# A change to a kernel

A Trainium2 kernel in raw Bass. Each change is traced through the code before it is run; then its result is given, and at the end why.

## The inputs

From the reference program:

~~~python
kernel_name = 'mk_gnn_resnorm_d2_gnn_r8_989f23'
~~~

The reference program's inputs, by name, type and shape:

~~~text
x: float32 [12500, 64]
src: int32 [400000]
dst: int32 [400000]
edge_attr_64: float32 [400000, 64]
L0_gnn_W1_l: float32 [64, 64]
L0_gnn_b1_l: float32 [64]
L0_gnn_W1_r: float32 [64, 64]
L0_gnn_W2_l: float32 [64, 64]
L0_gnn_b2_l: float32 [64]
L0_gnn_W2_r: float32 [64, 64]
L1_gnn_Wq: float32 [64, 64]
L1_gnn_bq: float32 [64]
L1_gnn_Wk: float32 [64, 64]
L1_gnn_bk: float32 [64]
L1_gnn_We: float32 [64, 64]
L1_gnn_be: float32 [64]
L1_gnn_Wv: float32 [64, 64]
L1_gnn_bv: float32 [64]
~~~

## The kernel

This version passes the check below. Parts that the changes do not touch are left out, as marked.

~~~python
from contextlib import ExitStack
import numpy as np
import concourse.bass as bass
from concourse import mybir
F32 = mybir.dt.float32
BF16 = mybir.dt.bfloat16
F16 = mybir.dt.float16
I32 = mybir.dt.int32
ALU = mybir.AluOpType
ACT = mybir.ActivationFunctionType
AX = mybir.AxisListType.X
ENG = mybir.EngineType
P = 128
D = 64
HEADS = 4
HD = D // HEADS
K = 5
SLOTS = 5
SPLIT = 3
ROW = SPLIT * D
PAIRS = -(-K // 2)
# ... lines 22 to 28 stand in the diff
W = 10
NUMBERS = 4
PARTS = ((0, 3), (3, 5))
EPS = 1e-5
def program(nc, x, edges, dst, W1l, b1, W1r, W2l, b2, W2r, Wq, bq, Wk, bk, We, be, Wv, bv, edge_attr, out):
    N = x.shape[0]
    E = dst.shape[0]
    NB = -(-N // P)
    FULL = N // P
    REST = N - FULL * P
    GE = P * K
    G = E // GE
    TURNS = G // SLOTS
    BIG = TURNS // SUBS
# ... lines 43 to 60 left out
    with ExitStack() as ctx:
        def sb(name, shape, dt):
            return ctx.enter_context(nc.sbuf_tensor(name, shape, dt))
# ... lines 64 to 70 left out
        node_q = sb("node_q", [P, NB, ROW], BF16)
# ... lines 72 to 75 left out
        kv = sb("kv", [P, SLOTS, K, 2 * D], F32)
        kv_space = kv[:].rearrange("p u k f -> p (u k f)")
        sum_rows = kv_space[:, 0:(SLOTS + 1) * K * (D + 1)].rearrange("p (u k f) -> p u k f", u=SLOTS + 1, k=K)
        tiles_a, tiles_b = ((end - first) * EE_A for first, end in PARTS)
        sums_space = node_q[:].rearrange("p b f -> p (b f)").bitcast(F32)
        at = EE_A * 2 * PAIRS * D
        attr = sums_space[:, 0:at].rearrange("p (i f) -> p i f", i=EE_A)
        edge_space = sb("edge_space", [P, max(tiles_b, SLOTS) * K * D], F32)
        ee_out = (sums_space[:, at:at + tiles_a * K * D].rearrange("p (i f) -> p i f", i=tiles_a),
                  edge_space[:, 0:tiles_b * K * D].rearrange("p (i f) -> p i f", i=tiles_b))
        at += tiles_a * K * D
        counts = sums_space[:, at:at + NB * ROWS].rearrange("p (b r) -> p b r", b=NB)
        many = sums_space[:, at:at + NB * W]
        many16 = sums_space[:, at + NB * W:at + 3 * NB * W // 2].bitcast(F16)
        assert at + NB * ROWS <= NB * ROW // 2
# ... lines 91 to 100 stand in the diff
        def as_hots(tile, first):
            return tile[:, first:first + K * P].rearrange("p (k n) -> p k n", k=K)
        early, late = hot[:].rearrange("p u k n -> p (u k n)").bitcast(F32), message[:].rearrange("p u k d -> p (u k d)")
        sum_hot = (as_hots(early, 0), as_hots(early, K * P), as_hots(late, 0), as_hots(late, K * P))
        sum_hot_x = as_hots(kv_space, (SLOTS + 1) * K * (D + 1))
        assert (SLOTS + 1) * K * (D + 1) + K * P <= SLOTS * K * 2 * D
        place_hot = early[:, 2 * K * P:].bitcast(BF16).rearrange("p (k n) -> p k n", k=K)
        between = sb("between", [P, K * NB * W // 2], F32)
        pair_hot = between[:].bitcast(BF16).rearrange("p (k n) -> p k n", k=K)
        row_hots = (as_hots(between, 0), as_hots(between, K * P))
        spare_at = [2 * K * P]
        def spare(count, dt=F32):
            spare_at[0] += count
            assert spare_at[0] <= SLOTS * K * D
# ... lines 115 to 122 left out
        at = EE_A * 2 * PAIRS * D + tiles_a * K * D + NB * ROWS
        window = sums_space[:, at:at + 2 * GC].rearrange("p (m g) -> p m g", m=2)
        assert at + 2 * GC <= NB * ROW // 2
        after_h = node_h[:].rearrange("p b f -> p (b f)")
        hot32 = after_h[:, 0:SLOTS * K * P].rearrange("p (u k n) -> p u k n", u=SLOTS, k=K)
        at = SLOTS * K * P
        hot32_x = after_h[:, at:at + K * P].rearrange("p (k n) -> p k n", k=K)
        at += K * P
        hot_x = after_h[:, at:at + K * P // 2].bitcast(BF16).rearrange("p (k n) -> p k n", k=K)
        at += K * P // 2
        hotT_x = after_h[:, at:at + K * P // 2].bitcast(BF16).rearrange("p (k n) -> p k n", k=K)
        at += K * P // 2
# ... lines 135 to 140 stand in the diff
        assert 2 * D == P and CH * 5 * D <= K * NB * W // 2
        total = sb("total", [P, 2, CH], F32)
        raw_queries = message[:].rearrange("p u k d -> p (u k d)")[:, 0:3 * CH * D].rearrange("p (a i f) -> p a i f", a=3, i=CH)
        assert 3 * CH <= SLOTS * K
        var = sb("var", [P, NB], F32)
        std = sb("std", [P, NB], F32)
        ident = sb("ident", [P, P], F32)
        ident16 = sb("ident16", [P, P], BF16)
        iota = sb("iota", [P, P], BF16)
        base = sb("base", [P, NB], F32)
        assert 10 * D <= CH * 2 * D
        w_in = stage[0:D].rearrange("p i f -> p (i f)")[:, 0:10 * D].rearrange("p (w f) -> p w f", w=10)
        w1 = sb("w1", [P, D], F32)
        w2 = sb("w2", [P, D], F32)
# ... lines 155 to 159 left out
        ones16 = sb("ones16", [P, P], BF16)
        unused = sb("unused", [P, 1], F32)
        zero = sb("zero", [P, 1], F32)
        zeros16 = sb("zeros16", [P, K * D], BF16)
# ... lines 164 to 169 left out
        at = 3 * (G + 1)
        irow = later[:, at:at + 4 * G].bitcast(I32).rearrange("p (m g) -> p m g", m=4)
        at += 4 * G
        before = later[:, at:at + G + 1].bitcast(I32)
# ... lines 174 to 183 left out
        assert at + 2 * GC <= NB * 2 * D
        table = sb("table", [1, G + 8], I32)
        tables = attention_space[0:1].bitcast(I32)
        sum_table, counted_table = tables[:, 0:GS + 8], tables[:, GS + 8:GS + 8 + GC]
        assert GS + 8 + GC <= K * P // 2 + K * D
        ps_sum = psum("ps_sum", [P, 512])
        ps_t = psum("ps_t", [P, 1024])
        ps_e = psum("ps_e", [P, 512])
        ps_hot32 = psum("ps_hot32", [P, 512])
# ... lines 193 to 201 stand in the diff
        ps_windows = (ps_kv[:, 0:SUBS * (D + 1)].rearrange("p (s f) -> p s f", s=SUBS),
                      ps_kv[:, 512:512 + SUBS * (D + 1)].rearrange("p (s f) -> p s f", s=SUBS))
        numbers = ps_t[:, 512:1024].bitcast(F16)[:, 0:NB * W]
# ... lines 205 to 213 stand in the diff
        def halves_of(banks):
            return [(first, end, bank[:, 0:(end - first) * P]) for (first, end), bank in zip(HALVES, banks)]
        one_banks = (halves_of((ps_t[:, 0:512], ps_sum[:])), halves_of((ps_kv[:, 0:512], ps_kv[:, 512:1024])))
        one_products = (ps_q, ps_e)
        turned_rows = (stageT, stage)
        two_banks = (ps_t[:, 0:512], ps_t[:, 512:1024], ps_sum[:])
        two_order = []
        for c in range(-1, CHUNKS + 1):
            two_order += [("normed", c - 1, half) for half in range(2) if 0 <= c - 1]
            two_order += [("rows", c + 1, half) for half in range(2) if c + 1 < CHUNKS]
        def two_use(kind, c, half):
            at = two_order.index((kind, c, half))
            first, end = HALVES[half]
# ... lines 227 to 246 left out
        def hold(engine):
            engine.nop(nofuse=True)
        class Pass:
            def __init__(self, name):
                self.got = [sem(f"{name}_got{u}") for u in range(SLOTS)]
                self.hot = sem(f"{name}_hot")
                self.summed = sem(f"{name}_summed")
                self.step = sem(f"{name}_step")
                self.added = sem(f"{name}_added")
                if name != "att":
                    self.x_hot, self.x_summed, self.x_added = (sem(f"{name}_x_{n}") for n in ("hot", "summed", "added"))
                    self.pair_hot, self.counted, self.copied = (sem(f"{name}_{n}") for n in ("pair_hot", "counted", "copied"))
                    self.rows, self.row_hot, self.row_summed = (sem(f"{name}_{n}") for n in ("rows", "row_hot", "row_summed"))
                    self.o_got, self.o_hot, self.o_summed, self.o_added, self.o_step = (
                        sem(f"{name}_o_{n}") for n in ("got", "hot", "summed", "added", "step"))
                    self.number = sem(f"{name}_number")
                else:
                    self.ee = [sem(f"att_ee{i}") for i in range(len(PARTS))]
                    self.hot_t = sem("att_hot_t")
                    self.hot_c = sem("att_hot_c")
                    self.query = sem("att_query")
                    self.scored = sem("att_scored")
                    self.clipped = sem("att_clipped")
                    self.weight = sem("att_weight")
                    self.message = sem("att_message")
        class Stage:
            def __init__(self, name, layer=False, table=False, norm=False):
# ... lines 274 to 278 left out
                if norm:
                    self.totalled, self.spread = sem(f"{name}_totalled"), sem(f"{name}_spread")
                    self.centred, self.squared = sem(f"{name}_centred"), sem(f"{name}_squared")
                    self.var, self.std, self.rooted = sem(f"{name}_var"), sem(f"{name}_std"), sem(f"{name}_rooted")
                    self.normed = sem(f"{name}_normed")
                self.stored = sem(f"{name}_stored")
        class Extra:
            def __init__(self):
                self.hot, self.hot_t, self.hot_c = sem("x_hot"), sem("x_hot_t"), sem("x_hot_c")
                self.query = sem("x_query")
                self.hot32, self.summed, self.added = sem("x_hot32"), sem("x_summed"), sem("x_added")
        sum_x, sum_h, att, extra = Pass("sx"), Pass("sh"), Pass("att"), Extra()
# ... lines 291 to 301 left out
        def counted_words(engine, turn, n):
            _, words = nc.values_load_multi_w_load_instructions(
                counted_table[0:1, bass.ds(turn, n)],
                engines=[engine], min_val=0, max_val=2**31 - 1,
                skip_runtime_bounds_check_because="any word is one of the table's, which are not negative")
            return [((w >> 15) & 127, (w >> 8) & 127, (w >> 1) & 127, w & 1) for w in words]
        def sum_words(engine, turn, ahead, n):
            _, words = nc.values_load_multi_w_load_instructions(
                sum_table[0:1, bass.ds(turn * SUM_SLOTS + (BEHIND + 1 - ahead), n)],
                engines=[engine], min_val=0, max_val=2**31 - 1,
                skip_runtime_bounds_check_because="any word is one of the table's, which are not negative")
# ... lines 313 to 319 stand in the diff
        tiles_at = {}
        for s in range(SUBS):
            for k in range(K):
                tiles_at.setdefault(3 * s + (1 if k < 2 else 2), []).append((s, k))
        copied_at = {3 * s + 4: s for s in range(SUBS)}
        beyond_at = {3 * s + SLOTS: s for s in range(SUBS)}
# ... lines 326 to 328 left out
        def block_at(b):
            return nc.s_assert_within(
                b, 0, NB - 1, skip_runtime_bounds_check_because="blocks come from destinations below N, by the table")
        def over_features(a):
            return a.rearrange("p (i o) -> p i o", o=1).to_broadcast([P, CH, D])
        @block.sync
        def _(sp):
# ... lines 336 to 347 left out
            def store_rows(d, view, tile, parts):
                with sp.Fori(0, CHUNKS) as c:
                    sp.wait_ge(d.ready, c * parts + parts)
                    sp.dma_start(view[:, bass.ds(c * CH, CH), :], tile[:, bass.ds(c * CH, CH), :]).then_inc(d.stored, 16)
            def load_sources(part, ring, landed, slots, first_group):
                sp.wait_ge(ids_in, 16 * landed)
                first, end = PARTS[part]
                sp.dma_start(src_ids[:, first * slots:end * slots, :],
                             edges_v[:, bass.ds(ring * (SUBS * slots) + (first_group + first * slots), (end - first) * slots), 0:K]).then_inc(ids_in, 16)
            def load_destinations(first, count):
                sp.dma_start(dst_ids[:, bass.ds(first * K, count * K)].rearrange("p (g k) -> p g k", g=count),
                             edges_v[:, bass.ds(first, count), K:2 * K]).then_inc(dst_in, 16)
            def load_edges(ring):
                load_destinations(ring * SUM_RING + GC, SUM_RING)
                load_destinations(ring * SUBS, SUBS)
                sp.dma_start(counted_src[:, bass.ds(ring * (SUBS * K), SUBS * K)].rearrange("p (g k) -> p g k", g=SUBS),
                             edges_v[:, bass.ds(ring * SUBS, SUBS), 0:K]).then_inc(dst_in, 16)
            def load_attr(e, per):
                sp.dma_start(attr[:, 0:per, 0:K * D], attr_v[:, bass.ds(e, per), :]).then_inc(attr_in, 16)
            def feed_sums(p, phase, first_e, per):
                def refill(j, T, ring, rings, following, sources):
# ... lines 369 to 372 left out
                    for part, (_, end) in enumerate(PARTS):
                        if j + 1 == end:
                            sp.wait_ge(p.summed, (T * SUBS + end) * SUM_SLOTS + FREE)
# ... lines 376 to 386 left out
                if not phase:
                    sp.wait_ge(dst_in, 16 * 3 * BIG)
                    sp.dma_start(dst_ids[:, G * K:].rearrange("p (g k) -> p g k", g=AHEAD), edges_v[:, 0:AHEAD, K:2 * K]).then_inc(dst_in, 16)
# ... lines 390 to 395 left out
            def feed_attention(p):
                sp.wait_ge(ee_stored, 16 * 2 * BIG * len(PARTS))
                def products(t):
                    for part, (first, end) in enumerate(PARTS):
                        sp.wait_ge(p.message, t * SLOTS + end)
                        sp.dma_start(ee_in[:, first:end].rearrange("p u k f -> p u (k f)"),
                                     ee_v[:, bass.ds(t * SLOTS + first, end - first), :]).then_inc(p.ee[part], 16)
# ... lines 403 to 425 left out
            with sp.Fori(0, CHUNKS - 1) as c:
                sp.wait_ge(d_end.normed, c + 1)
                sp.dma_start(out_full[:, bass.ds(c * CH, CH), :], node_x[:, bass.ds(c * CH, CH), D:2 * D]).then_inc(d_end.stored, 16)
            sp.wait_ge(d_end.normed, CHUNKS)
            sp.dma_start(out_full[:, (CHUNKS - 1) * CH:FULL, :], node_x[:, (CHUNKS - 1) * CH:FULL, D:2 * D]).then_inc(d_end.stored, 16)
# ... lines 431 to 433 left out
        def _(pool):
# ... lines 435 to 485 left out
            def scale(c, d):
                pool.wait_ge(d.rooted, c + 1)
                z = node_x[:, c * CH:(c + 1) * CH, D:2 * D]
                nc.gpsimd.tensor_tensor(z, z, over_features(std[:, c * CH:(c + 1) * CH]), ALU.mult).then_inc(d.normed, 1)
# ... lines 490 to 514 left out
        def _(pe):
# ... lines 516 to 525 left out
            nc.tensor.matmul(ps_e[:, 0:2 * GC], srow[:, 0, 0:P], window_row.rearrange("p m g -> p (m g)"), start=True, stop=True).then_inc(windows_spread, 1)
# ... lines 527 to 531 left out
            def turn_attr(i, e, landed):
                pe.wait_ge(attr_in, landed)
                pe.wait_ge(ee_copied, e + 1)
                for pair in range(PAIRS):
                    tp = nc.tensor.transpose(ps_t[:, pair * P:(pair + 1) * P], attr[:, i, pair * P:(pair + 1) * P], ident[:])
                tp.then_inc(ee_turned, 1)
# ... lines 538 to 544 left out
            def sum_pairs(p, phase, first_e, per, nodes, width, rows_there, there):
# ... lines 546 to 581 left out
                with pe.Fori(0, BIG) as T:
                    for j in range(SUBS):
                        t = T * SUBS + j
                        words = sum_words(ENG.PE, t, 0, SUM_SLOTS)
                        for u in range(SUM_SLOTS):
                            at = j * SUM_SLOTS + u
                            before, first, more = words[u]
                            g = t * SUM_SLOTS + u
                            pe.wait_ge(p.got[at % SLOTS], (T * (SUM_RING // SLOTS) + at // SLOTS) * (16 * K) + 16 * K)
                            pe.wait_ge(p.hot, g + (1 if at % 2 else 2))
# ... lines 592 to 612 left out
            def turn_blocks(nodes, c, first, end, bank, done, columns_of=slice(None)):
                for i in range(first, end):
                    tp = nc.tensor.transpose(bank[:, (i - first) * P:(i - first + 1) * P], nodes[:, c * CH + i, columns_of], ident[:])
                tp.then_inc(done, 1)
            def layer_one(d):
                def turn(c):
                    pe.wait_ge(d.meant, c + 1)
                    for half, (first, end, bank) in enumerate(one_banks[c % 2]):
                        if c >= 2:
                            pe.wait_ge(d.copied, 2 * (c - 2) + half + 1)
                        turn_blocks(node_x, c, first, end, bank, d.turned)
# ... lines 624 to 636 left out
            def layer_two(d, kvq):
                def turn(kind, c):
                    if kind == "rows":
                        pe.wait_ge(d.meant, c + 1)
                    else:
                        pe.wait_ge(d.normed, c + 1)
                    for half, (first, end) in enumerate(HALVES):
                        at, bank = two_use(kind, c, half)
                        if at >= 3:
                            pe.wait_ge(d.copied, at - 2)
                        if kind == "rows":
                            turn_blocks(node_h, c, first, end, bank, d.turned)
                        else:
                            turn_blocks(node_x, c, first, end, bank[0:D], d.turned, slice(D, 2 * D))
# ... lines 651 to 668 left out
                turn("rows", 0)
                for c in range(CHUNKS):
                    multiply(c)
                    if c > 0:
                        turn("normed", c - 1)
                    if c + 1 < CHUNKS:
                        turn("rows", c + 1)
                    if c > 0:
# ... lines 677 to 687 stand in the diff
                    for s in range(SPLIT):
# ... lines 689 to 711 stand in the diff
                nc.tensor.matmul(ps_query[u][:, 0:1], ones16[:], zeros16[:, 0:1], start=False, stop=True).then_inc(p.query, 1)
            def extra_sums(x, word, u):
                before, first, more = word
# ... lines 715 to 738 stand in the diff
            sum_pairs(sum_x, 0, 0, EE_A, node_x1, D + 1, x_in, 32)
            layer_one(d_one)
            sum_pairs(sum_h, 1, EE_A * TURNS, EE_B, node_h, D, d_one.ready, CHUNKS)
            layer_two(d_two, d_kvq)
            attend(att, extra)
        @block.scalar
        def _(act):
# ... lines 746 to 748 left out
            nc.scalar.dma_start(irow, span_dram.rearrange("m q r -> m (q r)").rearrange("(o m) g -> o m g", o=1)).then_inc(span_landed, 16)
# ... lines 750 to 755 left out
            def layer_one(d):
                for c in range(CHUNKS):
                    for half, (first, end, bank) in enumerate(one_banks[c % 2]):
                        act.wait_ge(d.turned, 2 * c + half + 1)
                        copy_turned(bank, turned_rows[c % 2], first, end).then_inc(d.copied, 1)
            def square(c, d, into):
                act.wait_ge(d.centred, c + 1)
                nc.scalar.activation(into, node_x[:, c * CH:(c + 1) * CH, D:2 * D], ACT.Square).then_inc(d.squared, 1)
            def root(c, d):
                act.wait_ge(d.var, c + 1)
                nc.scalar.activation(std[:, c * CH:(c + 1) * CH], var[:, c * CH:(c + 1) * CH], ACT.Sqrt).then_inc(d.std, 1)
            def layer_two(d, kvq):
                def copy_part(kind, c):
                    for half, (first, end) in enumerate(HALVES):
                        at, bank = two_use(kind, c, half)
                        act.wait_ge(d.turned, at + 1)
                        if kind == "rows":
                            copy_turned(bank, stageT, first, end).then_inc(d.copied, 1)
                        else:
                            copy_turned(bank[0:D], stage_rows[0:D], first, end).then_inc(d.copied, 1)
# ... lines 776 to 793 left out
            def edge_tiles(p, first_e, per, parts_before):
# ... lines 795 to 801 left out
                def copy_tile(e):
                    act.wait_ge(ee_turned, e + 1)
                    act.wait_ge(ee_made, e + 1)
                    nc.scalar.copy(attrT[:], ps_t[:, 0:PAIRS * P].rearrange("p (i j) -> p i j", i=PAIRS)).then_inc(ee_copied, 1)
# ... lines 806 to 809 left out
                with act.Fori(0, BIG) as T:
                    for part, (first, end) in enumerate(PARTS):
# ... lines 812 to 825 left out
                        nc.scalar.dma_start(ee_v[:, bass.ds(first_e + T * (SUBS * per) + first * per, (end - first) * per), :],
                                            ee_out[part][:, 0:(end - first) * per, :]).then_inc(ee_stored, 16)
                        act.wait_ge(ee_stored, parts * 16)
            edge_tiles(sum_x, 0, EE_A, 0)
            layer_one(d_one)
            edge_tiles(sum_h, EE_A * TURNS, EE_B, BIG * len(PARTS))
            nc.scalar.activation(unused[:], zero[:], ACT.Sqrt)
# ... lines 833 to 847 stand in the diff
                        n = before + j
                        act.wait_ge(x.query, n + 1)
                        hold(act)
# ... lines 851 to 872 stand in the diff
                if c > 0:
                    root(c - 1, d_end)
            root(CHUNKS - 1, d_end)
        @block.vector
        def _(dve):
            v = nc.vector
            class Steps:
                def __init__(self, s, base=0):
                    self.s, self.base, self.n = s, base, 0
                def link(self, ins):
                    ins.then_inc(self.s, 1)
                    self.n += 1
# ... lines 885 to 890 stand in the diff
            v.engine_nop().then_inc(extra.query, 1)
            for p in (sum_x, sum_h):
                for _ in range(FREE):
                    v.engine_nop().then_inc(p.summed, 1)
                for _ in range(K):
                    v.engine_nop().then_inc(p.counted, 1)
                for one in (p.copied, p.rows, p.o_added):
                    v.engine_nop().then_inc(one, 1)
            for _ in range(SLOTS - 1):
                v.engine_nop().then_inc(att.message, 1)
# ... lines 901 to 922 left out
            v.tensor_tensor(span[:, 1, :], span[:, 1, :], span[:, 4, :], ALU.bitwise_or).then_inc(span_ready, 1)
# ... lines 924 to 938 left out
            v.engine_nop().then_inc(w_ready, 1)
# ... lines 940 to 952 left out
            v.tensor_copy(window_row[:, 0, :], irow[:, 2, 0:GC]).then_inc(windows_ready, 1)
# ... lines 954 to 957 left out
            v.tensor_tensor(sum_table[:, BEHIND + 1:GS + BEHIND + 1], before_s[:, 0:GS], irow[:, 1, GC:G], ALU.bitwise_or)
            st.link(v.tensor_single_scalar(crow_i[:, 1, :], irow[:, 2, 0:GC], 7, ALU.arith_shift_right))
            v.tensor_copy(crow[:, 2, 0:GC], crow_i[:, 1, :])
            st.link(v.tensor_copy(crow[:, 0, 0:GC], irow[:, 3, 0:GC]))
            v.tensor_scalar(crow[:, 3, 0:GC], crow[:, 2, 0:GC], 1.0, float(NB - 1), ALU.add, ALU.min)
            st.link(v.tensor_tensor_scan(crow[:, 1, 1:GC + 1], srow[:, 0, 0:GC], crow[:, 0, 0:GC], 0.0, ALU.mult, ALU.add))
            st.link(v.scalar_tensor_tensor(crow[:, 4, 0:GC], crow[:, 1, 0:GC], float(1 << 15), crow[:, 0, 0:GC], ALU.mult, ALU.add))
            st.link(v.scalar_tensor_tensor(crow[:, 5, 0:GC], crow[:, 3, 0:GC], float(1 << 8), crow[:, 4, 0:GC], ALU.mult, ALU.add))
            st.link(v.scalar_tensor_tensor(crow[:, 6, 0:GC], crow[:, 2, 0:GC], 2.0, crow[:, 5, 0:GC], ALU.mult, ALU.add))
            v.tensor_copy(counted_table[:, 0:GC], crow[:, 6, 0:GC])
            dve.wait_ge(windows_spread, 1)
            v.tensor_copy(window, ps_e[:, 0:2 * GC].rearrange("p (m g) -> p m g", m=2)).then_inc(table_ready, 1)
            dve.wait_ge(table_ready, 1)
            def attention_table():
# ... lines 972 to 979 stand in the diff
                                       ALU.subtract, ALU.is_equal).then_inc(ready, 1)
            def add_rows(b, sums, nodes, count_edges):
                if count_edges:
                    v.tensor_tensor(degree[:, bass.ds(b, 1)], degree[:, bass.ds(b, 1)], sums[:, D:D + 1], ALU.add)
                return v.tensor_tensor(nodes[:, bass.ds(b, 1), 0:D], nodes[:, bass.ds(b, 1), 0:D],
                                       sums[:, 0:D].rearrange("p (o f) -> p o f", o=1), ALU.add)
            def sum_one_hots(g, b, into, ready):
                v.scalar_tensor_tensor(into, dst_ids[:, bass.ds((g + GC) * K, K)].rearrange("p (k o) -> p k o", o=1).to_broadcast([P, K, P]),
                                       base[:, bass.ds(b, 1)], sum_columns.rearrange("p (o n) -> p o n", o=1).to_broadcast([P, K, P]),
                                       ALU.subtract, ALU.is_equal).then_inc(ready, 1)
            def ring_numbers(p, T):
                s = Steps(p.number, T * NUMBERS)
                edges = bass.ds(T * (SUBS * K), SUBS * K)
# ... lines 993 to 1010 left out
            def beyond_window(p, T, s, nodes, count_edges):
                skipped, _, _, some = counted_words(ENG.DVE, T * SUBS + s, 1)[0]
                with dve.If(some):
                    v.tensor_scalar(outside[:, 0, :], pair[:, s * K:(s + 1) * K], 4096.0, -1e6, ALU.is_lt, ALU.mult).then_inc(p.o_step, 1)
                    dve.wait_ge(p.o_step, skipped * 2 + 1)
                    v.tensor_tensor(outside[:, 1, :], outside[:, 0, :], dst_ids[:, bass.ds(T * (SUBS * K) + s * K, K)], ALU.add).then_inc(p.o_step, 1)
# ... lines 1017 to 1027 left out
            def add_windows(p, T, words, last_words, nodes, count_edges):
# ... lines 1029 to 1036 left out
                for g, word in zip(range(SUM_RING - BEHIND, SUM_RING), last_words):
                    dve.wait_ge(p.summed, T * SUM_RING + (g + FREE + 1))
# ... lines 1039 to 1046 left out
            def further(p, word, g, nodes, count_edges):
                before, first, more = word
# ... lines 1049 to 1057 left out
            def add_two(p, words, at, n, nodes, count_edges):
                add_rows(block_at(words[0][1]), ps_main[at % 4], nodes, count_edges).then_inc(p.added, 1)
                dve.wait_ge(p.added, n)
                return add_rows(block_at(words[1][1]), ps_main[at % 4 + 1], nodes, count_edges)
            def sum_ring(p, T, nodes, count_edges):
                ring_numbers(p, T)
                for j in range(SUBS):
                    t = T * SUBS + j
                    words = sum_words(ENG.DVE, t, BEHIND + 1, SUM_SLOTS + 2 * BEHIND + 1)
                    for u in range(SUM_SLOTS):
                        at = j * SUM_SLOTS + u
                        g = t * SUM_SLOTS + u
                        if at >= BEHIND:
                            dve.wait_ge(p.summed, g + (FREE + 1 - BEHIND))
# ... lines 1072 to 1075 left out
                        if at % 2:
                            dve.wait_ge(p.hot, g + 1)
# ... lines 1078 to 1082 left out
            def sum_pairs(p, nodes, count_edges, destinations_follow):
# ... lines 1084 to 1100 left out
                words = sum_words(ENG.DVE, TURNS, BEHIND, BEHIND)
                dve.wait_ge(p.hot, GS + BEHIND)
                add_two(p, words, 2, GS // 2 + 1, nodes, count_edges).then_inc(p.added, 1)
                dve.wait_ge(p.added, GS // 2 + 2)
            def mean(c, d, nodes):
                sums = nodes[:, c * CH:(c + 1) * CH, 0:D]
                v.tensor_tensor(sums, sums, over_features(degree[:, c * CH:(c + 1) * CH]), ALU.mult).then_inc(d.meant, 1)
            def centre(c, d):
# ... lines 1109 to 1111 left out
                v.scalar_tensor_tensor(z, over_features(total[:, c % 2]), -1.0 / D, z, ALU.mult, ALU.add).then_inc(d.centred, 1)
            def variance(c, d, squared):
# ... lines 1114 to 1117 left out
                v.tensor_scalar(of, of, 1.0 / D, EPS, ALU.mult, ALU.add).then_inc(d.var, 1)
# ... lines 1119 to 1131 left out
            for c in range(CHUNKS):
                h = node_h[:, c * CH:(c + 1) * CH, D:2 * D]
                dve.wait_ge(d_one.product, c + 1)
                v.tensor_tensor(h, products_in(one_products[c % 2]), bias[:, 0:1, :].to_broadcast([P, CH, D]), ALU.add).then_inc(d_one.read, 1)
# ... lines 1136 to 1141 left out
            def queries(c):
                if c >= 2:
                    dve.wait_ge(split_done, c - 1)
                for i, (first, count, part) in enumerate(kvq_parts):
                    dve.wait_ge(d_kvq.ready, len(kvq_parts) * c + i + 1)
                    read = v.tensor_scalar_mul(raw_queries[:, c % 2, first:first + count, :],
                                               part[:, 0:count * 3 * D].rearrange("p (i f) -> p i f", i=count)[:, :, 2 * D:], HD ** -0.5)
                read.then_inc(d_kvq.read, 1)
            mean(0, d_two, node_h)
            mean(1, d_two, node_h)
            for c in range(CHUNKS):
                z = node_x[:, c * CH:(c + 1) * CH, D:2 * D]
                dve.wait_ge(d_two.product, c + 1)
                v.tensor_tensor(z, z, products_in(ps_q), ALU.add).then_inc(d_two.read, 1)
# ... lines 1156 to 1160 left out
                inverse_root(c, d_two)
                if c > 0:
                    queries(c - 1)
            queries(CHUNKS - 1)
            st.link(v.tensor_copy(columns, iota[:]))
            dve.wait_ge(split_done, CHUNKS)
# ... lines 1167 to 1172 stand in the diff
                s.link(v.tensor_tensor(kq, kv[:, u, :, 0:D], ps_query[u][:, 0:K * D].rearrange("p (k f) -> p k f", k=K), ALU.mult))
                v.tensor_tensor(kqe, ee_in[:, u], kq, ALU.mult).then_inc(p.scored, 1)
                dve.wait_ge(p.scored, g + 2)
                s.link(v.tensor_reduce(score[:], kqe.rearrange("p k (h f) -> p (k h) f", h=HEADS), AX, ALU.add))
                v.tensor_scalar(clipped[:], score[:], -5.0, 5.0, ALU.max, ALU.min).then_inc(p.clipped, 1)
            def weigh(u, g):
                dve.wait_ge(p.weight, g + 1)
                v.tensor_tensor(
                    message[:, u].rearrange("p k (h f) -> p k h f", h=HEADS),
                    kv[:, u, :, D:2 * D].rearrange("p k (h f) -> p k h f", h=HEADS),
                    weight.rearrange("p (k h o) -> p k h o", k=K, o=1).to_broadcast([P, K, HEADS, HD]), ALU.mult).then_inc(p.message, 1)
            def add_sums(b, sums):
                nodes = node_x[:, bass.ds(block_at(b), 1), D:2 * D]
                return v.tensor_tensor(nodes, nodes, sums.rearrange("p (o f) -> p o f", o=1), ALU.add)
            def extra_hots(word, g):
                before, first, more = word
                with dve.If(more):
                    with dve.Fori(0, more) as j:
                        n = before + j
                        dve.wait_ge(x.query, n + 1)
                        hold(dve)
                        one_hot(g, block_at(first + j + 1), hot_x, x.hot)
            def extra_sums(word, g):
                before, first, more = word
                with dve.If(more):
                    with dve.Fori(0, more) as j:
                        n = before + j
                        b = block_at(first + j + 1)
# ... lines 1201 to 1215 stand in the diff
                    for part, (first, _) in enumerate(PARTS):
                        if u == first:
# ... lines 1218 to 1240 stand in the diff
                if c > 0:
                    variance(c - 1, d_end, squares[:, (c - 1) * CH:c * CH, :])
                if c > 1:
                    inverse_root(c - 2, d_end)
            variance(CHUNKS - 1, d_end, squares[:, (CHUNKS - 1) * CH:, :])
            inverse_root(CHUNKS - 2, d_end)
            inverse_root(CHUNKS - 1, d_end)
def kernel(**inputs):
    import concourse.bacc as bacc
    from concourse.bass_utils import run_bass_kernel_spmd as run
    E = inputs["src"].shape[0]
# ... lines 1252 to 1268 left out
~~~

## The check

Each version is built for the chip and then run in the instruction-level simulator with its race detector on. The run must end, and the outputs must be finite and agree with the reference within bounds. A version can fail by a data race, a semaphore race, a deadlock, NaN or inf, wrong values, a read of memory that it has not written, or a refusal by the build. The simulator fills memory that was never written with NaN and refuses most reads of bytes that still belong to an earlier tile. The race detector takes semaphore waits and drains, with what follows from them, as order. Queue order serves between TensorE's matmuls and transposes, except in the row-tile case below; on another engine it does not order a compute instruction's write after an earlier compute instruction's read, whatever the distance. It also counts as data races, when nothing orders them, two engines on one PSUM bank and 32-partition quadrant, reads included; two matmuls from different row tiles of one tiling mode into one bank and quadrant; and two Pool instructions in which different Q7 cores both read or both write the same 16 partitions, the cores being counted from each operand's start partition. A wait on an engine's compute instruction covers its earlier compute instructions. Most reads of SBUF or PSUM bytes last written under another tensor's name are refused, padding included.

## Change 1, to the kernel above

~~~diff
--- before.py
+++ after.py
@@ -22,7 +22,7 @@
 CH = 7
 SUBS = 5
 EE_A, EE_B = 3, 2
-AHEAD = 2
+AHEAD = 4
 SUM_SLOTS = SLOTS - 1
 BEHIND = 2
 FREE = SLOTS - 1
@@ -91,10 +91,8 @@
         ee_in = edge_space[:, 0:SLOTS * K * D].rearrange("p (u k f) -> p u k f", u=SLOTS, k=K)
         hot = sb("hot", [P, SLOTS, K, P], BF16)
         attention_space = sb("attention_space", [P, K * P // 2 + K * D], F32)
-        hotT = attention_space[:, 0:K * P // 2].bitcast(BF16).rearrange("p (k n) -> p k n", k=K)
         kqe = attention_space[:, K * P // 2:].rearrange("p (k f) -> p k f", k=K)
         attrT = sb("attrT", [P, PAIRS, P], F32)
-        q_block = sb("q_block", [P, ROW], BF16)
         score = sb("score", [P, K * HEADS], F32)
         clipped = sb("clipped", [P, K * HEADS], F32)
         message = sb("message", [P, SLOTS, K, D], F32)
@@ -135,6 +133,10 @@
         q_block_x = after_h[:, at:at + ROW // 2].bitcast(BF16)
         assert at + ROW // 2 <= NB * D
         squares = after_h[:, NB * D:].rearrange("p (b f) -> p b f", b=NB)
+        turned_hots = [between[:, i * K * P // 2:(i + 1) * K * P // 2].bitcast(BF16).rearrange("p (k n) -> p k n", k=K) for i in range(2)]
+        at = K * P
+        query_blocks = [between[:, at + i * ROW // 2:at + (i + 1) * ROW // 2].bitcast(BF16) for i in range(2)]
+        assert at + ROW <= K * NB * W // 2
         stage = between[:, 0:CH * 2 * D].rearrange("p (i f) -> p i f", i=CH)
         stageT = between[:, CH * 2 * D:CH * 4 * D].rearrange("p (i f) -> p i f", i=CH)
         mid = between[:, CH * 4 * D:CH * 5 * D].rearrange("p (i f) -> p i f", i=CH)
@@ -193,9 +195,12 @@
         ps_hot = ps_hot32[:].bitcast(BF16)
         ps_q = psum("ps_q", [P, 512])
         ps_kv = psum("ps_kv", [P, 1024])
-        ps_query = (ps_q, ps_kv[:, 512:1024], ps_q, ps_kv[:, 512:1024], ps_e)
+        ps_query = (ps_q, ps_kv[:, 0:512], ps_kv[:, 512:1024], ps_e, ps_t[:, 0:512])
+        ps_sums = (ps_sum[:, 0:D], ps_sum[:, D:2 * D])
+        ps_turned = (ps_hot, ps_sum[:, 192:512].bitcast(BF16))
+        assert 192 + K * P // 2 <= 512
         ps_main = [bank[:, half * (D + 1):(half + 1) * (D + 1)] for bank in (ps_sum, ps_q) for half in range(2)]
-        ps_extra = ps_kv[:, 0:512]
+        ps_extra = ps_sum[:, 2 * D:3 * D]
         ps_further = ps_hot32[:, 0:D + 1]
         ps_rows = ps_kv[0:ROWS, 0:D + 1]
         ps_counts = (ps_kv[:, 0:HALF * W], ps_kv[:, 512:512 + HALF * W])
@@ -205,9 +210,9 @@
         sum_columns = numbers[:, 0:P]
         assert W * NB >= P
         columns = ps_t[:, 896:1024]
-        weight = ps_t[:, 0:K * HEADS]
-        kq = ps_t[:, 64:64 + K * D].rearrange("p (k f) -> p k f", k=K)
-        assert CH * P <= 896
+        weight = ps_t[:, 512:512 + K * HEADS]
+        kq = ps_t[:, 544:544 + K * D].rearrange("p (k f) -> p k f", k=K)
+        assert CH * P <= 896 and 544 + K * D <= 896
         HALVES = ((0, 4), (4, CH))
         kvq_parts = [(0, 2, ps_kv[:, 0:512]), (2, 2, ps_kv[:, 512:1024]), (4, 2, ps_e[:]), (6, 1, ps_hot32[:])]
         assert sum(count for _, count, _ in kvq_parts) == CH
@@ -313,7 +318,7 @@
             return [(w & 65535, (w >> 16) & 127, w >> 23) for w in words]
         def group_words(engine, turn, ahead, n):
             _, words = nc.values_load_multi_w_load_instructions(
-                table[0:1, bass.ds(turn * SLOTS + (1 - ahead), n)],
+                table[0:1, bass.ds(turn * SLOTS + (2 - ahead), n)],
                 engines=[engine], min_val=0, max_val=2**31 - 1,
                 skip_runtime_bounds_check_because="any word is one of the table's, which are not negative")
             return [(w & 65535, (w >> 16) & 127, w >> 23) for w in words]
@@ -677,11 +682,11 @@
                         keys_values_queries(c - 1)
                 turn("normed", CHUNKS - 1)
                 keys_values_queries(CHUNKS - 1)
-            def turn_hots(p, g, u):
+            def turn_hots(p, g, u, half):
                 pe.wait_ge(p.hot, g + 1)
                 hold(pe)
                 for k in range(K):
-                    tp = nc.tensor.transpose(ps_hot[:, k * P:(k + 1) * P], hot[:, u, k, :], ident16[:])
+                    tp = nc.tensor.transpose(ps_turned[half][:, k * P:(k + 1) * P], hot[:, u, k, :], ident16[:])
                 tp.then_inc(p.hot_t, 1)
             def query_rows(to, turned, block_rows):
                 for k in range(K):
@@ -689,23 +694,22 @@
                         mm = nc.tensor.matmul(to[:, k * D:(k + 1) * D], turned[:, k, :], block_rows[:, s * D:(s + 1) * D],
                                               start=False, stop=False)
                 return mm
-            def queries(p, g, u, scored):
-                pe.wait_ge(p.scored, scored)
+            def queries(p, g, u, half):
                 pe.wait_ge(p.hot_c, g + 1)
                 nc.tensor.matmul(ps_query[u][:, 0:K * D], ones16[:], zeros16[:], start=True, stop=False)
-                query_rows(ps_query[u], hotT, q_block)
+                query_rows(ps_query[u], turned_hots[half], query_blocks[half])
             def sum_messages(to, one_hots, messages, done):
                 for k in range(K):
                     mm = nc.tensor.matmul(to, one_hots[:, k, :], messages[:, k, :], start=(k == 0), stop=(k == K - 1))
                 mm.then_inc(done, 1)
-            def extra_queries(p, x, word, u):
+            def extra_queries(p, x, word, u, half):
                 before, first, more = word
                 with pe.If(more):
                     with pe.Fori(0, more) as j:
                         n = before + j
                         pe.wait_ge(x.hot, n + 1)
                         for k in range(K):
-                            tp = nc.tensor.transpose(ps_hot[:, k * P:(k + 1) * P], hot_x[:, k, :], ident16[:])
+                            tp = nc.tensor.transpose(ps_turned[half][:, k * P:(k + 1) * P], hot_x[:, k, :], ident16[:])
                         tp.then_inc(x.hot_t, 1)
                         pe.wait_ge(x.hot_c, n + 1)
                         query_rows(ps_query[u], hotT_x, q_block_x).then_inc(x.query, 1)
@@ -715,24 +719,33 @@
                 with pe.If(more):
                     with pe.Fori(0, more) as j:
                         pe.wait_ge(x.hot32, before + j + 1)
-                        sum_messages(ps_extra[:, 0:D], hot32_x, message[:, u], x.summed)
+                        sum_messages(ps_extra, hot32_x, message[:, u], x.summed)
             def attend(p, x):
-                turn_hots(p, 0, 0)
-                queries(p, 0, 0, 1)
-                extra_queries(p, x, group_words(ENG.PE, 0, 0, 1)[0], 0)
-                with pe.Fori(0, TURNS) as t:
-                    words = group_words(ENG.PE, t, 1, SLOTS + 2)
+                def turn(t, odd):
+                    words = group_words(ENG.PE, t, 1, SLOTS + 3)
                     for u in range(SLOTS):
                         g = t * SLOTS + u
-                        following = (u + 1) % SLOTS
-                        turn_hots(p, g + 1, following)
+                        half = (odd + u) % 2
+                        turn_hots(p, g + 3, (u + 3) % SLOTS, 1 - half)
                         pe.wait_ge(p.message, g + SLOTS)
-                        sum_messages(ps_sum[:, 0:D], hot32[:, (u - 1) % SLOTS], message[:, (u - 1) % SLOTS], p.summed)
-                        queries(p, g + 1, following, g + 1)
-                        extra_queries(p, x, words[u + 2], following)
+                        sum_messages(ps_sums[1 - half], hot32[:, (u - 1) % SLOTS], message[:, (u - 1) % SLOTS], p.summed)
+                        queries(p, g + 2, (u + 2) % SLOTS, half)
+                        extra_queries(p, x, words[u + 3], (u + 2) % SLOTS, half)
                         extra_sums(x, words[u], (u - 1) % SLOTS)
+                words = group_words(ENG.PE, 0, 0, 2)
+                turn_hots(p, 0, 0, 0)
+                turn_hots(p, 1, 1, 1)
+                queries(p, 0, 0, 0)
+                extra_queries(p, x, words[0], 0, 0)
+                turn_hots(p, 2, 2, 0)
+                queries(p, 1, 1, 1)
+                extra_queries(p, x, words[1], 1, 1)
+                with pe.Fori(0, TURNS // 2) as two:
+                    for odd in range(2):
+                        turn(two * 2 + odd, odd)
+                turn(TURNS - 1, 0)
                 pe.wait_ge(p.message, G + SLOTS)
-                sum_messages(ps_sum[:, 0:D], hot32[:, SLOTS - 1], message[:, SLOTS - 1], p.summed)
+                sum_messages(ps_sums[(G - 1) % 2], hot32[:, SLOTS - 1], message[:, SLOTS - 1], p.summed)
                 extra_sums(x, group_words(ENG.PE, TURNS, 1, 1)[0], SLOTS - 1)
             pe.wait_ge(table_ready, 1)
             pe.wait_ge(be_landed, 16 * 2 * PAIRS)
@@ -833,15 +846,13 @@
             layer_two(d_two, d_kvq)
             act.wait_ge(split_done, CHUNKS)
             p, x = att, extra
-            def copy_hots(g, u, first):
-                act.wait_ge(p.query, g)
-                hold(act)
-                nc.scalar.copy(q_block[:].rearrange("p (a f) -> p a f", a=1), node_q[:, bass.ds(block_at(first), 1), :])
+            def copy_hots(g, half, first):
+                nc.scalar.copy(query_blocks[half].rearrange("p (a f) -> p a f", a=1), node_q[:, bass.ds(block_at(first), 1), :])
                 act.wait_ge(p.hot_t, g + 1)
-                nc.scalar.copy(hotT, ps_hot[:, 0:K * P].rearrange("p (i j) -> p i j", i=K)).then_inc(p.hot_c, 1)
+                nc.scalar.copy(turned_hots[half], ps_turned[half][:, 0:K * P].rearrange("p (i j) -> p i j", i=K)).then_inc(p.hot_c, 1)
             def widen(u):
                 nc.scalar.copy(hot32[:, u], hot[:, u])
-            def extra_copies(word):
+            def extra_copies(word, half):
                 before, first, more = word
                 with act.If(more):
                     with act.Fori(0, more) as j:
@@ -851,22 +862,30 @@
                         nc.scalar.copy(q_block_x.rearrange("p (a f) -> p a f", a=1),
                                        node_q[:, bass.ds(block_at(first + j + 1), 1), :])
                         act.wait_ge(x.hot_t, n + 1)
-                        nc.scalar.copy(hotT_x, ps_hot[:, 0:K * P].rearrange("p (i j) -> p i j", i=K)).then_inc(x.hot_c, 1)
-            words = group_words(ENG.Activation, 0, 0, 1)
-            copy_hots(0, 0, words[0][1])
-            widen(0)
-            extra_copies(words[0])
-            nc.scalar.activation(unused[:], var[:, 0:1], ACT.Exp)
-            with act.Fori(0, TURNS) as t:
-                words = group_words(ENG.Activation, t, 0, SLOTS + 1)
+                        nc.scalar.copy(hotT_x, ps_turned[half][:, 0:K * P].rearrange("p (i j) -> p i j", i=K)).then_inc(x.hot_c, 1)
+            def attend(t, odd):
+                words = group_words(ENG.Activation, t, 0, SLOTS + 2)
                 for u in range(SLOTS):
                     g = t * SLOTS + u
-                    following = (u + 1) % SLOTS
-                    copy_hots(g + 1, following, words[u + 1][1])
+                    half = (odd + u) % 2
                     act.wait_ge(p.clipped, g + 1)
                     nc.scalar.activation(weight, clipped[:], ACT.Exp).then_inc(p.weight, 1)
-                    widen(following)
-                    extra_copies(words[u + 1])
+                    act.wait_ge(p.query, g + 1)
+                    hold(act)
+                    copy_hots(g + 2, half, words[u + 2][1])
+                    extra_copies(words[u + 2], half)
+                    widen((u + 1) % SLOTS)
+            words = group_words(ENG.Activation, 0, 0, 2)
+            for g in range(2):
+                copy_hots(g, g, words[g][1])
+            widen(0)
+            for g in range(2):
+                extra_copies(words[g], g)
+            nc.scalar.activation(unused[:], var[:, 0:1], ACT.Exp)
+            with act.Fori(0, TURNS // 2) as two:
+                for odd in range(2):
+                    attend(two * 2 + odd, odd)
+            attend(TURNS - 1, 0)
             nc.scalar.activation(unused[:], zero[:], ACT.Sqrt)
             for c in range(CHUNKS):
                 square(c, d_end, squares[:, c * CH:(c + 1) * CH, :])
@@ -885,6 +904,7 @@
                     dve.wait_ge(self.s, self.base + self.n)
             st = Steps(setup)
             v.engine_nop().then_inc(att.scored, 1)
+            v.engine_nop().then_inc(att.summed, 1)
             for s in (ee_copied, ee_made, sum_x.x_added, sum_h.x_added):
                 v.engine_nop().then_inc(s, 1)
             v.engine_nop().then_inc(extra.added, 1)
@@ -972,8 +992,8 @@
                 st.link(v.tensor_copy(srow[:, 1, 0:G], irow[:, 0, :]))
                 st.link(v.tensor_tensor_scan(srow[:, 2, 1:G + 1], srow[:, 0, 0:G], srow[:, 1, 0:G], 0.0, ALU.mult, ALU.add))
                 st.link(v.tensor_copy(before, srow[:, 2, :]))
-                v.tensor_copy(table[:, G + 1:G + 2], before[:, G:G + 1])
-                v.tensor_tensor(table[:, 1:G + 1], before[:, 0:G], irow[:, 1, :], ALU.bitwise_or)
+                v.tensor_copy(table[:, G + 2:G + 3], before[:, G:G + 1])
+                v.tensor_tensor(table[:, 2:G + 2], before[:, 0:G], irow[:, 1, :], ALU.bitwise_or)
             def one_hot(g, b, into, ready):
                 v.scalar_tensor_tensor(into, dst_ids[:, bass.ds(g * K, K)].rearrange("p (k o) -> p k o", o=1).to_broadcast([P, K, P]),
                                        base[:, bass.ds(b, 1)], columns.rearrange("p (o n) -> p o n", o=1).to_broadcast([P, K, P]),
@@ -1167,6 +1187,7 @@
             dve.wait_ge(d_kvq.stored, 16 * CHUNKS)
             hold(dve)
             v.memset(message[:, SLOTS - 1], 0.0)
+            v.memset(ps_sums[0], 0.0)
             v.memset(hot32[:, SLOTS - 1], 0.0).then_inc(att.message, 1)
             p, x = att, extra
             def score_edges(s, u, g):
@@ -1201,15 +1222,12 @@
                         one_hot(nc.s_assert_within(g, 0, G - 1, skip_runtime_bounds_check_because="the table's first word is 0"), b, hot32_x, x.hot32)
                         dve.wait_ge(x.added, n + 1)
                         dve.wait_ge(x.summed, n + 1)
-                        add_sums(b, ps_extra[:, 0:D]).then_inc(x.added, 1)
-            words = group_words(ENG.DVE, 0, 0, 2)
-            for u in range(2):
-                one_hot(u, block_at(words[u][1]), hot[:, u], p.hot)
-            extra_hots(words[0], 0)
-            with dve.Fori(0, TURNS) as t:
-                words = group_words(ENG.DVE, t, 1, SLOTS + 3)
+                        add_sums(b, ps_extra).then_inc(x.added, 1)
+            def attend(t, odd):
+                words = group_words(ENG.DVE, t, 2, SLOTS + AHEAD + 2)
                 for u in range(SLOTS):
                     g = t * SLOTS + u
+                    half = (odd + u) % 2
                     s = Steps(p.step, g * 2)
                     dve.wait_ge(p.got[u], t * (16 * K) + 16 * K)
                     hold(dve)
@@ -1218,23 +1236,35 @@
                             dve.wait_ge(p.ee[part], t * 16 + 16)
                     dve.wait_ge(p.query, g + 1)
                     score_edges(s, u, g)
-                    then = (u + 2) % SLOTS
-                    one_hot(g + 2, block_at(words[u + 3][1]), hot[:, then], p.hot)
-                    extra_hots(words[u + 2], g + 1)
-                    dve.wait_ge(x.added, words[u][0] + 1)
+                    then = (u + AHEAD) % SLOTS
+                    one_hot(g + AHEAD, block_at(words[u + AHEAD + 2][1]), hot[:, then], p.hot)
+                    extra_hots(words[u + 4], g + 2)
+                    dve.wait_ge(x.added, words[u + 1][0] + 1)
                     dve.wait_ge(p.summed, g + 1)
-                    add_sums(words[u][1], ps_sum[:, 0:D])
+                    hold(dve)
+                    add_sums(words[u][1], ps_sums[half])
                     weigh(u, g)
-                    extra_sums(words[u], g - 1)
-            word = group_words(ENG.DVE, TURNS, 1, 1)[0]
+                    extra_sums(words[u + 1], g - 1)
+            words = group_words(ENG.DVE, 0, 0, AHEAD)
+            for u in range(AHEAD):
+                one_hot(u, block_at(words[u][1]), hot[:, u], p.hot)
+            for u in range(2):
+                extra_hots(words[u], u)
+            with dve.Fori(0, TURNS // 2) as two:
+                for odd in range(2):
+                    attend(two * 2 + odd, odd)
+            attend(TURNS - 1, 0)
+            words = group_words(ENG.DVE, TURNS, 2, 3)
             dve.wait_ge(p.message, G + SLOTS)
-            dve.wait_ge(x.added, word[0] + 1)
+            dve.wait_ge(x.added, words[1][0] + 1)
             dve.wait_ge(p.summed, G + 1)
-            add_sums(word[1], ps_sum[:, 0:D]).then_inc(p.added, 1)
-            extra_sums(word, G - 1)
+            add_sums(words[0][1], ps_sums[G % 2]).then_inc(p.added, 1)
             dve.wait_ge(p.added, 1)
-            word = group_words(ENG.DVE, TURNS, 0, 1)[0]
-            dve.wait_ge(x.added, word[0] + 1)
+            dve.wait_ge(p.summed, G + 2)
+            add_sums(words[1][1], ps_sums[(G - 1) % 2]).then_inc(p.added, 1)
+            extra_sums(words[1], G - 1)
+            dve.wait_ge(p.added, 2)
+            dve.wait_ge(x.added, words[2][0] + 1)
             hold(dve)
             for c in range(CHUNKS):
                 centre(c, d_end)
~~~

### Trace

1. Hunks in order.
- `AHEAD` 2→4: length of the one-hot look-ahead and the count of `dst_ids` tail groups.
- `hotT` and `q_block` removed; `turned_hots[2]` and `query_blocks[2]` placed in `between`.
- `ps_query` becomes five banks: ps_q, ps_kv bank 0, ps_kv bank 1, ps_e, ps_t bank 0. `ps_sums` = `ps_sum[:, 0:64]` and `[:, 64:128]`; `ps_extra` = `ps_sum[:, 128:192]`; `ps_turned` = ps_hot32's bank and `ps_sum[:, 192:512]`. `weight` and `kq` move to ps_t's second bank.
- `group_words` offset and table write shift by one word.
- PE: `turn_hots`, `queries`, `extra_queries` take a half; `attend` runs in pairs of turns, with transposes three groups ahead and queries two ahead.
- ACT: copies two groups ahead.
- DVE: one extra `att.summed` nop, a memset of `ps_sums[0]`, one-hots four ahead, sums added two groups late, a new tail.

2. Spaces in `between`, counted in fp32: K*NB*W/2 = 25*NB words. `turned_hots` take 640 and `query_blocks` 192, so 832 in all, guarded by the printed assert. The earlier users `stage`, `stageT` and `mid` need CH*5*D = 2240 words under their own assert, so 832 fits. ACT writes both halves before PE reads them: `copy_hots` ends in `hot_c`, and `queries` waits `p.hot_c, g + 1`. This closes.

3. PSUM columns. `ps_sum` holds 0:64, 64:128, 128:192 and 192:512; K*P bf16 is 320 words, exactly 192+320 = 512. `kq` ends at 544+320 = 864, below `columns` at 896. All of `ps_sums`, `ps_extra` and `ps_turned[1]` share one 2 KiB bank across all 128 partitions.

4. Is the table shift consistent? Group g's word sits at index g+2. `group_words(t, ahead)` starts at 5t+2-ahead. DVE reads with ahead 2, so `words[u]` is group g-2 and `words[u + AHEAD + 2]` is g+4. PE with ahead 1 uses `words[u+3]` for g+2. ACT with ahead 0 uses `words[u+2]` for g+2. The last DVE read reaches index G-5+10 = G+5, inside G+8. The clearing of unused words is in left-out lines. The indices agree.

5. Does one-hot g+4 overwrite a slot in use? Its slot is (g-1)%5. ACT widens group g-1 at its step g-2, before the Exp of step g-1. DVE's `weigh(g-1)` waited `p.weight, g`, from that later Exp. PE's transposes of g-1 are older still, under query g. The one-hot at DVE step g therefore comes after every reader of the slot.

6. Can the counts deadlock? `p.hot` is 4 after the prologue and g+5 after DVE step g. PE step g waits g+4, available from step g-1. ACT step g waits `p.query` g+1, given by PE step g-2, or the prologue for g = 0 and 1. `copy_hots(g+2)` waits `hot_t` g+3, given by PE step g-1. `p.message` starts at 4 nops plus the memset's one, so 5; PE step g waits g+5, which is `weigh(g-1)`. `p.summed` starts at 1 and is g+2 after PE step g; DVE step g waits g+1, which is PE step g-1. Trip 0, a middle trip and the last all advance. No cycle.

7. Values: half is (odd+u)%2, the parity of g when turns are taken in pairs. PE step g writes the sum of g-1 to `ps_sums[1 - half]`; DVE step g reads `ps_sums[half]`, the sum of g-2, and uses `words[u][1]`, group g-2. They match. At g = 0 the memset supplies zeros. The tail reads the sums of G-2 and G-1. The final single turn needs an odd TURNS, which depends on E.

8. The question left is order inside the `ps_sum` bank. Take step 0. PE: `turn_hots(3, half 1)` waits `p.hot >= 4`, satisfied by the prologue, and transposes into `ps_sum[:, 192:512]`. It then waits message 5 (memset) and runs `sum_messages` into `ps_sums[1]`. DVE at step 0 waits `p.query >= 1` (prologue queries), scores, issues one-hot 4, waits `p.summed >= 1` (already met by the nop), then `add_sums(..., ps_sums[0])` reads the same bank. No DVE wait covers PE's step-0 transposes or sum, and neither PE wait covers DVE's step-0 read.

9. A middle step, g = 10. DVE reads `ps_sums[0]` after `p.summed >= 11`, which covers PE step 9. PE step 10 transposes group 13 into `ps_turned[1]` after `p.hot >= 14`, given by DVE step 9. Its matmuls into `ps_sums[1]` wait message 15, which is `weigh(9)`. DVE's read at step 10 comes after `weigh(9)`; PE's write also comes after `weigh(9)`; neither comes after the other. Could `p.query` order them indirectly? DVE step 10 waits query 11, queued on PE at step 8. Could `p.clipped` through ACT? ACT's `copy_hots(12)` needs `hot_t` 13, from PE step 9. That does not reach PE step 10 either. `hold(dve)` is a nop and adds no wait on PE.

10. In the old code the initial `p.summed` was 0, so DVE step g waited on PE step g's sum, and the next sum waited `weigh(g)`, after the add. That two-way order is lost with the extra nop. Disjoint columns do not help: the Trainium skill's PSUM page says that two engines on one bank and quadrant collide even at different addresses.

11. ACT in the same bank, odd g: after `p.clipped, g + 1`, ACT runs Exp and copies `ps_turned[1]` out of `ps_sum`. DVE meanwhile issues one-hot g+4 and `add_sums` from the same bank; only the later `weigh` waits for `p.weight`, which precedes the copy. ACT's read and DVE's read are unordered, and near in time. ACT's copy against PE's sum at that step has no order either: PE waits only `weigh(g-1)`.

12. Weighing. Slots, counts and values line up, and no hang appears. The faults are in the shared `ps_sum` bank: PE write against DVE read at every step, and ACT read against DVE read at odd steps. The missing order exists on every schedule, from step 0. The forecast is a data race by PSUM bank conflict.

Verdict before the run: it fails with a data race (chance of passing: 6 in 100).

### Result

The version failed with a data race.

~~~text
PsumBankConflict: PSUM bank conflict (core 0): DVE READ(ps_t) and the earlier Activation WRITE(ps_t) both use PSUM bank 2, partitions 0-31, and nothing orders them: the earlier instruction is Activation instruction #2030 and engine DVE is only synchronized with Activation instructions through #2025.
Prior Instruction I-9487 : ACT Activation wait:S[att_clipped]>=R[Activation_tmp_9484] out=[dt.float32@ps_t_set+512:[[1024, 128], [1, 20]]] in=[dt.float32@clipped_set:[[20, 128], [1, 20]], 0, 1, 0] func=ActivationFunctionType.Exp  update:S[att_weight]++1
Current Instruction I-18592 : DVE TensorScalarPtr out=[dt.bfloat16@hot_set+2560:[[3200, 128], [1, 640]]] in=[dt.int32@dst_ids_set:R[DVE_tmp_18599][[3145, 128], [1, 5], [0, 128]], dt.float32@base_set:R[DVE_tmp_18607][[98, 128], [1, 1]], dt.float32@ps_t_set+896:[[1024, 128], [0, 5], [1, 128]]] op0=AluOpType.subtract reverse0=False op1=AluOpType.is_equal reverse1=False apply_transpose=False is_tensor_scalar_addr=False is_scalar_tensor_tensor=True is_tensor_tensor_scan=False negate_second_output=False  update:S[att_hot]++1
~~~

## Trying a fix

The message pairs Activation's `Exp`, writing `weight` at ps_t+512, with DVE's one-hot, reading `columns` at ps_t+896: one 2 KiB bank. After `p.clipped`, ACT runs `Exp` while DVE issues one-hot g+4; DVE waits `p.weight` only later, in `weigh`. The change's `weight` line moved it beside `columns`. Steps 8 to 11 found the same slip in `ps_sum`, which needs mending too. `weight` needs a bank without `columns`, each sum and each turned half its own. Two banks suffice for queries: query g+2 waits `hot_c`, behind `clipped` g+1, after DVE read query g. `ps_extra` can join `weight`: PE writes it after `x.hot32`, hence after `weigh`, and DVE waits `x.summed`. This keeps the look-ahead; added waits would shorten it.

~~~diff
--- before.py
+++ after.py
@@ -196,10 +196,10 @@
         ps_q = psum("ps_q", [P, 512])
         ps_kv = psum("ps_kv", [P, 1024])
-        ps_query = (ps_q, ps_kv[:, 0:512], ps_kv[:, 512:1024], ps_e, ps_t[:, 0:512])
-        ps_sums = (ps_sum[:, 0:D], ps_sum[:, D:2 * D])
-        ps_turned = (ps_hot, ps_sum[:, 192:512].bitcast(BF16))
-        assert 192 + K * P // 2 <= 512
+        ps_query = (ps_q, ps_kv[:, 0:512])
+        ps_sums = (ps_sum[:, 0:D], ps_kv[:, 512:512 + D])
+        ps_turned = (ps_hot, ps_e[:].bitcast(BF16))
+        assert K * P // 2 <= 512
         ps_main = [bank[:, half * (D + 1):(half + 1) * (D + 1)] for bank in (ps_sum, ps_q) for half in range(2)]
-        ps_extra = ps_sum[:, 2 * D:3 * D]
+        ps_extra = ps_t[:, D:2 * D]
         ps_further = ps_hot32[:, 0:D + 1]
         ps_rows = ps_kv[0:ROWS, 0:D + 1]
@@ -211,5 +211,5 @@
         assert W * NB >= P
         columns = ps_t[:, 896:1024]
-        weight = ps_t[:, 512:512 + K * HEADS]
+        weight = ps_t[:, 0:K * HEADS]
         kq = ps_t[:, 544:544 + K * D].rearrange("p (k f) -> p k f", k=K)
         assert CH * P <= 896 and 544 + K * D <= 896
@@ -697,6 +697,6 @@
             def queries(p, g, u, half):
                 pe.wait_ge(p.hot_c, g + 1)
-                nc.tensor.matmul(ps_query[u][:, 0:K * D], ones16[:], zeros16[:], start=True, stop=False)
-                query_rows(ps_query[u], turned_hots[half], query_blocks[half])
+                nc.tensor.matmul(ps_query[half][:, 0:K * D], ones16[:], zeros16[:], start=True, stop=False)
+                query_rows(ps_query[half], turned_hots[half], query_blocks[half])
             def sum_messages(to, one_hots, messages, done):
                 for k in range(K):
@@ -713,6 +713,6 @@
                         tp.then_inc(x.hot_t, 1)
                         pe.wait_ge(x.hot_c, n + 1)
-                        query_rows(ps_query[u], hotT_x, q_block_x).then_inc(x.query, 1)
-                nc.tensor.matmul(ps_query[u][:, 0:1], ones16[:], zeros16[:, 0:1], start=False, stop=True).then_inc(p.query, 1)
+                        query_rows(ps_query[half], hotT_x, q_block_x).then_inc(x.query, 1)
+                nc.tensor.matmul(ps_query[half][:, 0:1], ones16[:], zeros16[:, 0:1], start=False, stop=True).then_inc(p.query, 1)
             def extra_sums(x, word, u):
                 before, first, more = word
@@ -1191,6 +1191,6 @@
             v.memset(hot32[:, SLOTS - 1], 0.0).then_inc(att.message, 1)
             p, x = att, extra
-            def score_edges(s, u, g):
-                s.link(v.tensor_tensor(kq, kv[:, u, :, 0:D], ps_query[u][:, 0:K * D].rearrange("p (k f) -> p k f", k=K), ALU.mult))
+            def score_edges(s, u, g, half):
+                s.link(v.tensor_tensor(kq, kv[:, u, :, 0:D], ps_query[half][:, 0:K * D].rearrange("p (k f) -> p k f", k=K), ALU.mult))
                 v.tensor_tensor(kqe, ee_in[:, u], kq, ALU.mult).then_inc(p.scored, 1)
                 dve.wait_ge(p.scored, g + 2)
@@ -1236,5 +1236,5 @@
                             dve.wait_ge(p.ee[part], t * 16 + 16)
                     dve.wait_ge(p.query, g + 1)
-                    score_edges(s, u, g)
+                    score_edges(s, u, g, half)
                     then = (u + AHEAD) % SLOTS
                     one_hot(g + AHEAD, block_at(words[u + AHEAD + 2][1]), hot[:, then], p.hot)
~~~

`columns` and `kq` now share a bank that only DVE uses during attention; `weight` and `ps_extra` share another, ordered by `p.clipped`, `p.weight`, `x.hot32` and `x.summed`. Sums, turned halves and queries take six separate banks, so all eight are used. No semaphore count changes. The new risk is query reuse after two groups, covered through `clipped` and `hot_c`. A later fault in left-out feeds or table clearing may still show, but passing looks more likely. Chance of passing: 82 in 100.

The patched version passed the check.

The run confirms that the patch cures the reported conflict and removes the `ps_sum` pairs; the patched version was not run on a chip. No wait was added, so the two-group look-ahead stands. The try's "added waits would shorten it" does not hold for the reported pair: by the printed waits, a wait for `p.weight` before the one-hot would order that pair and leave the distances of the look-ahead as they are. The patch gives up a bank per query slot, five becoming two. Its moves of `weight`, `ps_sums`, `ps_turned` and `ps_extra` were run together, so none is proven alone.

## Why change 1 failed

The deciding rule is in the Trainium skill's PSUM page: two engines on one bank and quadrant at the same time conflict, disjoint columns included. That page measured a ScalarE write against a VectorE read raising `PSUM_COLLISION`, so overlapping accesses harm a chip as well.

Before the change ACT and DVE issued the Exp and the one-hot with no wait between them either. Only the placement protected them: `weight` and `kq` lay in ps_t's first bank, apart from `columns`.

The trace in hindsight. The verdict, a data race by PSUM bank conflict, was right, but it was reached by another pair of accesses. Step 12's "The faults are in the shared `ps_sum` bank" is incomplete: the reported pair lies in ps_t's second bank.

Step 3 decided the miss. It set `kq` "below `columns` at 896" and compared addresses only, leaving out that ACT writes `weight` in that bank. Step 11 even placed the one-hot beside the Exp without naming `columns`.

The `ps_sum` conflicts of steps 8 to 11 follow from the printed waits, but no message names them. The patched version lacks them: `ps_sums` is split over ps_sum and ps_kv's second bank, and `ps_turned[1]` is in ps_e. Step 4's clearing of table words rested on unprinted facts.

To carry over. When a change moves a PSUM view, list every other view in its new 512-word bank and each engine that touches it, then check that waits, direct or through another engine, order every two accesses by different engines to one 32-partition quadrant of it; disjoint columns settle nothing.
